# Reworked end of the feed-forward phase: final gate/up chunk, quantisation and down-projection order, output staging slots and final rows

A Trainium2 kernel in raw Bass, reviewed for correctness before it was run.

## The reference

~~~python
import numpy as np
import jax
import jax.numpy as jnp
def _softmax(x, axis=-1):
    return jax.nn.softmax(x, axis=axis)
def _gelu(x):
    return jax.nn.gelu(x, approximate=True)
def _silu(x):
    return jax.nn.silu(x)
def _sigmoid(x):
    return jax.nn.sigmoid(x)
def _layernorm(x, axis=-1, eps=1e-05):
    m = jnp.mean(x, axis=axis, keepdims=True)
    v = jnp.var(x, axis=axis, keepdims=True)
    return (x - m) / jnp.sqrt(v + eps)
def _scatter_add(tgt, idx, src, axis=0):
    return tgt.at[idx].add(src)
def _segment_sum(src, seg, n):
    return jax.ops.segment_sum(src, seg, n)
kernel_name = 'mk_xattn_ffn_d1_seqx_r2_3396af'
def setup_inputs(seed: int=0):
    np.random.seed(seed)
    _w = jnp.asarray
    def _rec_inputs():
        import jax
        import jax.numpy as jnp
        _rk = jax.random.key(seed)
        x = -0.000125 + 0.9999 * jax.random.normal(jax.random.fold_in(_rk, 1), (8, 512, 512), jnp.float32)
        _lenS = 512 - jax.random.randint(jax.random.fold_in(_rk, 7), (8,), 0, max(1, 512 // 4) + 1, jnp.int32)
        _lenS2 = 77 - jax.random.randint(jax.random.fold_in(_rk, 8), (8,), 0, max(1, 77 // 4) + 1, jnp.int32)
        _ctx_768P = jax.random.normal(jax.random.fold_in(_rk, 11), (8, 16, 384), jnp.float32)
        _ctx_768c = jax.random.dirichlet(jax.random.fold_in(_rk, 511), 0.3 * jnp.ones((16,), jnp.float32), (8, 77))
        _ctx_768t = jnp.einsum('bsk,bkd->bsd', _ctx_768c, _ctx_768P)
        _ctx_768t = _ctx_768t * jax.lax.rsqrt(jnp.mean(jnp.square(_ctx_768t)) + 1e-12) * 0.953939
        ctx_768 = 0.00272024 + 0.999456 * (_ctx_768t + 0.3 * jax.random.normal(jax.random.fold_in(_rk, 611), (8, 77, 384), jnp.float32))
        return (x, ctx_768)
    x, ctx_768 = _rec_inputs()
    def _L0_xattn_setup():
        import jax, jax.numpy as jnp
        import numpy as np
        QUERY_DIM = 512
        CONTEXT_DIM = 384
        HEADS = 8
        DIM_HEAD = 64
        INNER = HEADS * DIM_HEAD
        key = jax.random.key(seed)
        ks = jax.random.split(key, 7)
        B, S, L = (8, 2048, 77)
        x = jax.random.normal(ks[0], (B, S, QUERY_DIM), dtype=jnp.float32)
        context = jax.random.normal(ks[1], (B, L, CONTEXT_DIM), dtype=jnp.float32)
        Wq = jax.random.normal(ks[2], (QUERY_DIM, INNER), dtype=jnp.float32) * QUERY_DIM ** (-0.5)
        Wk = jax.random.normal(ks[3], (CONTEXT_DIM, INNER), dtype=jnp.float32) * CONTEXT_DIM ** (-0.5)
        Wv = jax.random.normal(ks[4], (CONTEXT_DIM, INNER), dtype=jnp.float32) * CONTEXT_DIM ** (-0.5)
        Wo = jax.random.normal(ks[5], (INNER, QUERY_DIM), dtype=jnp.float32) * INNER ** (-0.5)
        bo = jax.random.normal(ks[6], (QUERY_DIM,), dtype=jnp.float32) * 0.01
        return {'x': x, 'context': context, 'Wq': Wq, 'Wk': Wk, 'Wv': Wv, 'Wo': Wo, 'bo': bo}
    _L0_xattn_all = _L0_xattn_setup()
    _L0_xattn_in = {k: v for k, v in _L0_xattn_all.items() if k in ('Wq', 'Wk', 'Wv', 'Wo', 'bo')}
    del _L0_xattn_all
    def _L0_ffn_setup():
        import jax, jax.numpy as jnp
        import numpy as np
        QMAX = 127.0
        def _ste_round(v):
            return v + jax.lax.stop_gradient(jnp.round(v) - v)
        def _act_fake_quant(x, clip_factor):
            scale = jax.nn.sigmoid(clip_factor) * jnp.max(jnp.abs(x)) / QMAX
            return jnp.clip(_ste_round(x / scale), -QMAX - 1.0, QMAX) * scale
        def _weight_fake_quant(w):
            scale = jnp.max(jnp.abs(w), axis=1, keepdims=True) / QMAX
            return jnp.clip(_ste_round(w / scale), -QMAX - 1.0, QMAX) * scale
        key = jax.random.key(seed)
        k1, k2, k3, k4 = jax.random.split(key, 4)
        B, S, H, I = (8, 4096, 512, 1408)
        return {'x': jax.random.normal(k1, (B, S, H), dtype=jnp.float32), 'clip_x': jnp.full((1,), 4.0, dtype=jnp.float32), 'clip_down': jnp.full((1,), 4.0, dtype=jnp.float32), 'w_gate': jax.random.normal(k2, (I, H), dtype=jnp.float32) * 0.02, 'w_up': jax.random.normal(k3, (I, H), dtype=jnp.float32) * 0.02, 'w_down': jax.random.normal(k4, (H, I), dtype=jnp.float32) * 0.02}
    _L0_ffn_all = _L0_ffn_setup()
    _L0_ffn_in = {k: v for k, v in _L0_ffn_all.items() if k in ('clip_x', 'clip_down', 'w_gate', 'w_up', 'w_down')}
    del _L0_ffn_all
    return {'x': x, 'ctx_768': ctx_768, 'L0_xattn_Wq': _L0_xattn_in['Wq'], 'L0_xattn_Wk': _L0_xattn_in['Wk'], 'L0_xattn_Wv': _L0_xattn_in['Wv'], 'L0_xattn_Wo': _L0_xattn_in['Wo'], 'L0_xattn_bo': _L0_xattn_in['bo'], 'L0_ffn_clip_x': _L0_ffn_in['clip_x'], 'L0_ffn_clip_down': _L0_ffn_in['clip_down'], 'L0_ffn_w_gate': _L0_ffn_in['w_gate'], 'L0_ffn_w_up': _L0_ffn_in['w_up'], 'L0_ffn_w_down': _L0_ffn_in['w_down']}
def reference(x, ctx_768, L0_xattn_Wq, L0_xattn_Wk, L0_xattn_Wv, L0_xattn_Wo, L0_xattn_bo, L0_ffn_clip_x, L0_ffn_clip_down, L0_ffn_w_gate, L0_ffn_w_up, L0_ffn_w_down):
    import jax
    import jax.numpy as jnp
    def _L0_xattn_ref(x, context, Wq, Wk, Wv, Wo, bo):
        import jax, jax.numpy as jnp
        import numpy as np
        QUERY_DIM = 512
        CONTEXT_DIM = 384
        HEADS = 8
        DIM_HEAD = 64
        INNER = HEADS * DIM_HEAD
        B, S, _ = x.shape
        L = context.shape[1]
        scale = DIM_HEAD ** (-0.5)
        q = (x @ Wq).reshape(B, S, HEADS, DIM_HEAD).transpose(0, 2, 1, 3)
        k = (context @ Wk).reshape(B, L, HEADS, DIM_HEAD).transpose(0, 2, 1, 3)
        v = (context @ Wv).reshape(B, L, HEADS, DIM_HEAD).transpose(0, 2, 1, 3)
        attn = jnp.einsum('bhsd,bhld->bhsl', q, k) * scale
        attn = jax.nn.softmax(attn, axis=-1)
        out = jnp.einsum('bhsl,bhld->bhsd', attn, v)
        out = out.transpose(0, 2, 1, 3).reshape(B, S, INNER)
        return out @ Wo + bo
    def _L0_ffn_ref(x, clip_x, clip_down, w_gate, w_up, w_down):
        import jax, jax.numpy as jnp
        import numpy as np
        QMAX = 127.0
        def _ste_round(v):
            return v + jax.lax.stop_gradient(jnp.round(v) - v)
        def _act_fake_quant(x, clip_factor):
            scale = jax.nn.sigmoid(clip_factor) * jnp.max(jnp.abs(x)) / QMAX
            return jnp.clip(_ste_round(x / scale), -QMAX - 1.0, QMAX) * scale
        def _weight_fake_quant(w):
            scale = jnp.max(jnp.abs(w), axis=1, keepdims=True) / QMAX
            return jnp.clip(_ste_round(w / scale), -QMAX - 1.0, QMAX) * scale
        xq = _act_fake_quant(x, clip_x[0])
        gate = jnp.einsum('bsh,ih->bsi', xq, _weight_fake_quant(w_gate))
        up = jnp.einsum('bsh,ih->bsi', xq, _weight_fake_quant(w_up))
        h = _act_fake_quant(jax.nn.silu(gate) * up, clip_down[0])
        return jnp.einsum('bsi,hi->bsh', h, _weight_fake_quant(w_down))
    x = x + _L0_xattn_ref(_layernorm(x, axis=-1), ctx_768, L0_xattn_Wq, L0_xattn_Wk, L0_xattn_Wv, L0_xattn_Wo, L0_xattn_bo)
    x = x + _L0_ffn_ref(_layernorm(x, axis=-1), L0_ffn_clip_x, L0_ffn_clip_down, L0_ffn_w_gate, L0_ffn_w_up, L0_ffn_w_down)
    return x
_drawn_inputs = setup_inputs
def setup_inputs(seed=0):
    import zlib
    import numpy as np
    out = dict(_drawn_inputs(seed))
    spreads = {}
    factors = {'L0_xattn_bo': 4.982}
    for name, (base, spread) in spreads.items():
        noise = np.random.default_rng([zlib.crc32(name.encode()), seed]).standard_normal(out[name].shape)
        drawn = base * np.exp(spread * noise) if base else spread * noise
        out[name] = jnp.asarray(drawn.astype(out[name].dtype))
    for name, factor in factors.items():
        out[name] = (out[name] * factor).astype(out[name].dtype)
    return out
~~~

## The kernel before

This version passed the check below.

Parts that the change does not touch are left out, as marked.

~~~python
import concourse.bass as bass
from concourse import mybir
from contextlib import ExitStack
class Chain:
    def __init__(self, nc, ctx):
        self.nc, self.ctx = nc, ctx
        self.sems, self.count = {}, {}
        self.queue = {k: [] for k in ("pe", "act", "dve", "pool", "sp")}
        self.seen = {k: {} for k in self.queue}
    def add(self, engine, fn, waits=(), sig=None, by=1):
        need = []
        for tok in waits:
            if tok is None:
                continue
            name, value = tok
            if self.seen[engine].get(name, 0) < value:
                self.seen[engine][name] = value
                need.append((self.sems[name], value))
        sem = None
        if sig is not None:
            if sig not in self.sems:
                self.sems[sig] = self.ctx.enter_context(self.nc.semaphore(sig))
                self.count[sig] = 0
            sem = self.sems[sig]
            self.count[sig] += by
        self.queue[engine].append((need, fn, sem, by))
        return (sig, self.count[sig]) if sig is not None else None
    def dma(self, engine, out, in_, waits, sig):
        f32, f32r = mybir.dt.float32, mybir.dt.float32r
        out, in_ = (v.bitcast(f32) if v.dtype == f32r else v for v in (out, in_))
        return self.add(engine, lambda e: e.dma_start(out, in_), waits, sig, 16)
    def dma_turn(self, out, in_, waits, sig):
        return self.add("sp", lambda e: e.dma_start_transpose(out, in_), waits, sig, 16)
    def dma_add(self, out, in_, waits, sig):
        return self.add("pool", lambda e: e.dma_start(out, in_, accum_op=mybir.AluOpType.add), waits, sig, 16)
    def run(self, engine, e):
        for need, fn, sem, by in self.queue[engine]:
            for s, v in need:
                e.wait_ge(s, v)
            ins = fn(e)
            if sem is not None:
                ins.then_inc(sem, by)
class Tokens(dict):
    def get(self, key):
        return None if isinstance(key, int) and key < 0 else self[key]
def block_kernel(nc, x, xT, ctxT, Wq, Wk, Wv, Wo, bo, clip_x, clip_h, w_gate, w_up, w_down, out):
    f32, f32r, bf16 = mybir.dt.float32, mybir.dt.float32r, mybir.dt.bfloat16
    ALU, ACT, AX = mybir.AluOpType, mybir.ActivationFunctionType, mybir.AxisListType
    NB, L, H, D, I = 8, 77, 8, 512, 1408
    NT, NI = 32, 11
    HL = H * L
    MAGIC = 12582912.0
    EPS = 1e-5
    DEPTH = 6
    ctx = ExitStack()
    with ctx:
        c = Chain(nc, ctx)
        add, dma = c.add, c.dma
        def sb(stack, name, shape, dt=f32):
            return stack.enter_context(nc.sbuf_tensor(name, shape, dt))
        def dram(name, shape, dt):
            return nc.dram_tensor(name, shape, dt, kind="Internal").ap()
        vd = dram("v_halves", (NB * L, 2, D), f32)
        out_v = out.rearrange("(t p) d -> t p d", p=128)
        n2d = dram("n2_rows", (NT, 128, D), f32)
        wgud = dram("wgu_ints", (2 * I, D), bf16)
        wdd = dram("wd_ints", (D, I), bf16)
        hd = dram("h_spill", (2, 128, NI * 512), f32)
        identF = sb(ctx, "identF", [128, 128])
        identB = sb(ctx, "identB", [128, 128], bf16)
        ones = sb(ctx, "ones", [128, 128])
        bob = sb(ctx, "bob", [128, D])
        sdb = sb(ctx, "sdb", [128, D])
        r8 = sb(ctx, "r8", [128, NT])
        va = sb(ctx, "va", [128, NT])
        vb = sb(ctx, "vb", [128, NT])
        r2 = sb(ctx, "r2", [128, NT])
        mr2 = sb(ctx, "mr2", [128, NT])
        mhalf = sb(ctx, "mhalf", [128, 1])
        magic = sb(ctx, "magic", [128, 1])
        amx = sb(ctx, "amx", [128, NT])
        hmx = sb(ctx, "hmx", [128, NB * NI])
        mv1 = sb(ctx, "mv1", [128, NT, 2])
        mv2 = sb(ctx, "mv2", [128, NT, 2])
        bn1 = sb(ctx, "bn1", [128, 2, 6])
        bn2 = sb(ctx, "bn2", [128, 2, 6])
        wmx = sb(ctx, "wmx", [128, 26])
        wsc = sb(ctx, "wsc", [128, 26])
        wiv = sb(ctx, "wiv", [128, 26])
        fsc = sb(ctx, "fsc", [128, 22])
        mx8 = sb(ctx, "mx8", [128, 2, H])
        sm8 = sb(ctx, "sm8", [128, 2, H])
        rs8 = sb(ctx, "rs8", [128, 2, H])
        clips = sb(ctx, "clips", [128, 2])
        sge = sb(ctx, "sge", [128, 2])
        sgp = sb(ctx, "sgp", [128, 2])
        sg = sb(ctx, "sg", [128, 2])
        warm = sb(ctx, "warm", [1, 2])
        gcol = sb(ctx, "gcol", [128, 2])
        gtop = sb(ctx, "gtop", [128, 2])
        g2 = sb(ctx, "g2", [128, 2, 2])
        early = ExitStack()
        wqs = sb(early, "wqs", [128, 2, 4, D], f32r)
        xTr = sb(early, "xTr", [128, 4, 512])
        xTs = sb(early, "xTs", [128, 2, 4, 512], f32r)
        XR = 9
        xn = sb(early, "xn", [128, XR, D])
        wos = sb(early, "wos", [128, 2, 4, D], f32r)
        kst = sb(early, "kst", [128, NB, 4, 2 * L])
        setup = ExitStack()
        wkr = sb(setup, "wkr", [128, 3, D])
        ctr = sb(setup, "ctr", [128, 3, NB * L])
        wqr = sb(setup, "wqr", [128, 4, D])
        wks = sb(setup, "wks", [128, 2, 3, D], f32r)
# ... lines 115 to 118 left out
        wvs = sb(setup, "wvs", [128, 2, 3, D], f32r)
        cts = sb(setup, "cts", [128, 2, 3, NB * L], f32r)
        setup.close()
        late = ExitStack()
        UR = 3
        RR = 4
        P = sb(late, "P", [128, UR, HL])
        PN = sb(late, "PN", [128, 2, 640])
# ... lines 127 to 138 left out
        tail = ExitStack()
        wgu = sb(tail, "wgu", [128, 4 * 2 * I], bf16)
        n2b = sb(tail, "n2b", [128, 2, 4, D])
        qb = sb(tail, "qb", [128, 4, D], bf16)
        nT = sb(tail, "nT", [128, 2, 4, 4, 128], bf16)
        SR = 3
        sil = sb(tail, "sil", [128, SR, 512])
        wd = sb(tail, "wd", [128, NI, D], bf16)
        h = sb(tail, "h", [128, DEPTH, NI, 512])
        tail.close()
        QO = ctx.enter_context(nc.psum_tensor("QO", [128, 1024], f32))
        SP = ctx.enter_context(nc.psum_tensor("SP", [128, 1024], f32))
        PTP = ctx.enter_context(nc.psum_tensor("PTP", [128, 1024], f32))
        WOP = ctx.enter_context(nc.psum_tensor("WOP", [128, 512], f32))
        MI = ctx.enter_context(nc.psum_tensor("MI", [128, 512], f32))
        state = {"use": 0, "banks": [QO[:, 0:512], QO[:, 512:1024]], "free": [(), ()]}
        def three(ps, pairs):
            def fn(e):
                n = len(pairs)
                for i, (lh, ll, rh, rl) in enumerate(pairs):
                    e.matmul(ps, lh, rh, start=(i == 0), stop=False)
                    e.matmul(ps, lh, rl, start=False, stop=False)
                    m = e.matmul(ps, ll, rh, start=False, stop=(i == n - 1))
                return m
            return fn
        def qo_bank(pairs_of, width, rows, waits):
            at = state["use"] % len(state["banks"])
            state["use"] += 1
            bank = state["banks"][at][0:rows, 0:width]
            return at, bank, add("pe", three(bank, pairs_of), [*state["free"][at], *waits], "qo_mm")
        def qo_product(pairs_of, width, rows, waits, outs, out_waits):
            at, bank, t = qo_bank(pairs_of, width, rows, waits)
            for k, (view, hi, lo) in enumerate(outs(bank)):
                th = add("act", lambda e, a=hi, b=view: e.activation(a, b, ACT.Copy), [t, *out_waits],
                         "qo_hi")
                tl = add("dve", lambda e, a=lo, b=view, h_=hi: e.tensor_tensor(
                    a, b, h_.bitcast(f32), ALU.subtract), [th, *out_waits], "qo_lo")
                last = (th, tl)
            state["free"][at] = (last[1],)
            return last
        def copy(engine, dst, src, waits, sig):
# ... lines 180 to 188 left out
        def load_k(k):
            dma("sp", ctr[:, k, :], ctx_v[k], [], f"ld_k{k}")
            t_lk[k] = dma("act", wkr[:, k, :], wk_v[k], [], f"ld_k{k}")
        load_k(0)
        dma("sp", wqr[:, 0:2, :], wq_v[:, 0:2, :], [], "ld_wq")
        t_wq = dma("act", wqr[:, 2:4, :], wq_v[:, 2:4, :], [], "ld_wq")
        load_k(1)
        load_k(2)
        xT_v = xT.rearrange("(k p) n -> p k n", p=128)
        def load_xT(b, waits):
            return dma("sp", xTr[:, :, :], xT_v[:, :, b * 512:(b + 1) * 512], waits, "ld_xT")
        t_xT = {0: load_xT(0, [])}
        t_wv = dma("sp", wvr[:, :, :], Wv.rearrange("(k p) n -> p k n", p=128), [], "ld_wv")
        x_v = x.rearrange("(t p) d -> t p d", p=128)
        t_xn = Tokens()
        def load_xn(n, waits):
            t_xn[n] = dma("sp", xn[:, n % XR, :], x_v[n], waits, f"ld_xn{n % XR}")
        load_xn(0, [])
        t_wo = dma("sp", wor[:, :, :], Wo.rearrange("(k p) n -> p k n", p=128), [], "ld_wo")
        for n in range(1, 4):
            load_xn(n, [])
        t_bo = dma("sp", bob[:, :], bo.partition_broadcast(128), [], "ld_bo")
        dma("sp", clips[:, 0:1], clip_x.partition_broadcast(128), [], "ld_clip")
        t_clip = dma("sp", clips[:, 1:2], clip_h.partition_broadcast(128), [], "ld_clip")
        t_ones = add("pool", lambda e: e.memset(ones[:, :], 1.0), [], "c_one")
        t_kz = add("pool", lambda e: e.memset(kst[:, :, :, :], 0.0), [], "c_kz")
# ... lines 215 to 224 left out
        def split_k(k):
# ... lines 226 to 228 left out
            t_kw[k] = less("dve", wks[:, 1, k, :], wkr[:, k, :], wks[:, 0, k, :], [t_kh[k]], "sp_lo")
        k_banks = [QO[:, 0:512], QO[:, 512:1024], SP[:, 0:512], SP[:, 512:1024], PTP[:, 0:512],
                   PTP[:, 512:1024], MI[:, :], WOP[:, :]]
        def k_mm(m, k, which, waits):
            half, j = m // 4, m % 4
            s = slice(half * 308, half * 308 + 308)
            w = slice(j * 128, j * 128 + 128)
            def fn(e):
                for i in which:
                    r = e.matmul(k_banks[m][:, 0:308], wks[:, int(i == 1), k, w], cts[:, int(i == 2), k, s],
                                 start=(k == 0 and i == 0), stop=(k == 2 and i == 1))
                return r
            return add("pe", fn, waits, "qo_mm")
        def warm_up(e):
            for _ in range(12):
                m = e.matmul(WOP[:, 0:128], ones[:, :], ones[:, :], start=True, stop=True)
            return m
        add("pe", warm_up, [t_ones])
        split_k(0)
        wsum = [vst[:, 0, i, :].bitcast(f32) for i in range(2)]
# ... lines 249 to 253 left out
        for i, waits in ((0, [t_ch[0], t_kh[0]]), (2, [t_cl[0]]), (1, [t_kw[0]])):
            for m in range(7):
                k_mm(m, 0, (i,), waits)
        t_cs = add("pe", lambda e: e.matmul(WOP[:, :], ones[:, :], wsum[0], start=True, stop=True),
                   [t_ones, t_s1], "wq_sum")
        split_k(1)
# ... lines 260 to 263 left out
        def centre(k):
            t_wqc[k] = add("dve", lambda e: e.scalar_tensor_tensor(
                out=wqr[:, k, :], in0=WOP[:, :], scalar=-1.0 / D, in1=wqr[:, k, :],
                op0=ALU.mult, op1=ALU.add), [t_cs], "wq_c")
        def split_wq(k, engine):
            t_wqh[k] = copy("act", wqs[:, 0, k, :], wqr[:, k, :], [t_wqc[k]], "sp_hi")
            if engine is not None:
                t_wql[k] = less(engine, wqs[:, 1, k, :], wqr[:, k, :], wqs[:, 0, k, :], [t_wqh[k]],
                                "wq_lo_" + engine)
# ... lines 273 to 277 left out
        def k_out(m):
            half, j = m // 4, m % 4
            b4 = slice(4 * half, 4 * half + 4)
            for g, engine in enumerate(("act", "act" if m == 0 else "dve")):
                t_kl[m, g] = copy(engine, kst[64 * g:64 * g + 64, b4, j, L * g:L * g + L],
                                  k_banks[m][64 * g:64 * g + 64, 0:308].rearrange("p (b l) -> p b l", b=4),
# ... lines 284 to 313 left out
        def v_rows(r):
            m = min(128, NB * L - r * 128)
            w = slice(r * 128, r * 128 + m)
            pairs = [(cts[:, 0, k, w], cts[:, 1, k, w], wvs[:, 0, k, :], wvs[:, 1, k, :])
                     for k in range(3)]
            last = qo_product(pairs, 512, m, [t_wvl, t_ctxl], lambda bank: [
                (bank, vst[0:m, r % 2, 0, :], vst[0:m, r % 2, 1, :])], [t_v.get(r - 2)])
            t_v[r] = dma("sp", vd[r * 128:r * 128 + m], vst[0:m, r % 2], list(last), f"st_v{r % 2}")
        t_qh, t_S, t_sub, t_PT, t_PV, t_pl, t_Wo = [Tokens() for _ in range(7)]
        t_vb, t_exp, t_norm, t_r8, t_xb, t_x1, t_x1s, t_n2, t_n2s, t_am, t_mv2, t_r2 = [
            Tokens() for _ in range(12)]
        t_ph = Tokens()
# ... lines 326 to 329 left out
        def split_lo(b, k, engine="pool"):
            t = less(engine, xTs[:, 1, k, :], xTr[:, k, :], xTs[:, 0, k, :], [t_xhs[b, k]],
                     "xT_lo_" + engine)
            t_xTs[b] = [u for u in (t_xTs[b] if b in t_xTs else []) if u[0] != t[0]] + [t]
        def q_chunk(b, m):
            w = slice(m * 128, m * 128 + 128)
            pairs = [(wqs[:, 0, k, w], wqs[:, 1, k, w], xTs[:, 0, k, :], xTs[:, 1, k, :])
                     for k in range(4)]
            if (b, m) == (0, 0):
                at, bank = 0, state["banks"][0]
                state["use"] = 1
                for k in range(4):
                    def fn(e, k=k):
                        e.matmul(bank, pairs[k][0], pairs[k][2], start=(k == 0), stop=False)
                        e.matmul(bank, pairs[k][0], pairs[k][3], start=False, stop=False)
                        return e.matmul(bank, pairs[k][1], pairs[k][2], start=False, stop=(k == 3))
                    t_qh[b, m] = add("pe", fn, [*state["free"][0], t_wql[k], t_xl[k]], "qo_mm")
            else:
                at, bank, t_qh[b, m] = qo_bank(pairs, 512, 128, [t_wql[2], t_wql[3], *t_xTs[b]])
# ... lines 349 to 353 left out
        def load_vb(b):
            waits = [t_v[(b * L + L - 1) // 128], t_v[b * L // 128], t_PV.get(b - 1), t_vb["zero"]]
            for half in range(2):
                c0 = half * 64
# ... lines 358 to 451 left out
        def PV(b, j):
# ... lines 453 to 458 left out
            hi, lo = os_[:, 0, j, :], os_[:, 1, j, :]
            waits = [t_Wo.get(4 * b - 1)] + t_flat
            th = add("act", lambda e: e.activation(hi, bank, ACT.Copy), [t_PV[b], *waits], "qo_hi")
            t_oss[b, j] = add("dve", lambda e: e.tensor_tensor(lo, bank, hi.bitcast(f32), ALU.subtract),
# ... lines 463 to 532 left out
        W_ORDER = [*range(22)]
# ... lines 534 to 608 left out
        DEFER = (1, 2)
        def attend(s):
# ... lines 611 to 661 left out
            elif t < 3:
                if t == 1 and b + 1 < NB and s != 1:
                    q_chunk(b + 1, t)
                when("s", S, s + 1)
# ... lines 666 to 675 left out
                when("w", w_inverse, s - 1)
                if b + 1 < NB:
                    if t == 2 or s == 1:
                        q_chunk(b + 1, t)
                    if t == 2:
# ... lines 681 to 699 left out
                when("wo", second_stats, s - 5)
                if t == 2 and 1 <= b and b + 2 < NB:
                    for k in range(4):
                        split_hi(b + 2, k)
# ... lines 704 to 708 left out
                if t not in DEFER:
                    PT_low(s)
            else:
                when("s", S, s + 1)
                when("s", soft_max, s + 1)
                if s > 3:
                    PT_low(s - 1)
                else:
                    v_rows(4)
                    PT(s)
# ... lines 719 to 722 left out
                when("s", soft_exp, s + 1)
                if s > 3 and b + 2 < NB:
                    split_lo(b + 2, 3, "dve")
                when("wo", wo, s - 5)
# ... lines 727 to 752 left out
            when("s", soft_norm, s + 1)
            more = t == 2 and b + 2 < NB
            if more:
                for k in range(2 if s == 2 else 3):
                    split_lo(b + 2, k)
                when("w", w_integer, s - 1)
            else:
                when("w", w_integer, s - 1)
                if t != 0:
# ... lines 762 to 764 left out
            if more:
                when("wo", second_scale, s - 5)
                when("x", first_scale, s + 3)
                when("x", first_bias, s + 3)
            if t == 3 and 1 <= b and b + 2 < NB:
                q_chunk(b + 2, 0)
            if s == 0:
# ... lines 772 to 775 left out
        def load_n2(b, waits):
            for tt in range(4):
                t_nl[b, tt] = dma("sp", n2b[:, b % 2, tt, :], n2d[4 * b + tt], waits, f"ld_n2b{b % 2}{tt}")
        def load_wgu(k):
            c.dma_turn(wgu[:, :].rearrange("p (k n) -> p k n", k=4)[:, k, :], wgud[:, k * 128:k * 128 + 128],
                     [t_qh[7, 3], t_ws[24], t_ws[25]], "ld_wgu")
        def last_batch():
# ... lines 783 to 857 left out
        for s in range(28):
# ... lines 859 to 861 left out
            if s == 3:
                t_flat = [t_v[4], t_v[3], t_wol, ("qo_mm", c.count["qo_mm"])]
            if s == 27:
                load_wgu(0)
                load_wgu(1)
        last_batch()
        t_wgu = ("ld_wgu", c.count["ld_wgu"])
        gone = [t_S[31], t_q[7]]
        for r in range(4):
            dgt = wraw[:, 0, r * 128:r * 128 + 128]
            t_dg = add("act", lambda e, r=r, dgt=dgt: e.activation(dgt, identF[:, :], ACT.Identity,
                                                                   scale=wsc[:, 22 + r:23 + r]),
                       [t_idF, t_wsc[25], t_wb[24], t_wb[25]], "dg")
        for n in range(28, NT):
# ... lines 876 to 880 left out
            second_scale(n)
            for at in {28: (24, 25), 29: (26, 27), 30: (28,), 31: (29, 30)}[n]:
                largest(at)
            if n == 30:
                load_n2(0, gone + [t_n2s[tt] for tt in range(4)])
        add("act", lambda e: e.activation(warm[:, :], sge[0:1, :], ACT.Silu), [t_sge], "warm")
        last_normed(31)
        largest(31)
        load_n2(1, gone + [t_n2s[4 + tt] for tt in range(4)])
        def spread_scale(e):
            for r in range(4):
                m = e.matmul(QO[:, 512 + r * 128:640 + r * 128], ones[:, :], wraw[:, 0, r * 128:r * 128 + 128],
                             start=True, stop=True)
            return m
        t = add("pe", spread_scale, [t_dg, t_oss[7, 1]], "sd_mm")
        t_sdb = copy("act", sdb[:, :], QO[:, 512:1024], [t], "sdb")
        def keep_clock(n):
            def fn(e):
                for _ in range(n):
                    m = e.matmul(WOP[:, 0:128], ones[:, :], ones[:, :], start=True, stop=True)
                return m
            add("pe", fn, [t_x1[30]])
        def whole_scale(which, src, diag, diag_waits, waits, ahead, behind):
            keep_clock(ahead)
            a = add("dve", lambda e: e.tensor_reduce(gcol[:, which:which + 1], src, AX.X, ALU.max), waits,
                    "g_col")
            a = add("dve", lambda e: e.tensor_scalar_mul(diag, identF[:, :], gcol[:, which:which + 1]),
                    [a, *diag_waits], "g_dg")
            a = add("pe", lambda e: e.matmul(MI[:, 0:128], ones[:, :], diag, start=True, stop=True),
                    [a], "g_mm")
            keep_clock(behind)
            a = add("dve", lambda e: e.reduce_max(gtop[:, which:which + 1], MI[:, 0:128], AX.X), [a],
                    "g_top")
            a = add("dve", lambda e: e.tensor_scalar(g2[:, which, 0:1], gtop[:, which:which + 1],
                                                     sg[:, which:which + 1], 1.0 / 127.0, ALU.mult,
                                                     ALU.mult), [a, t_sg], "g_out")
            return add("dve", lambda e: e.reciprocal(g2[:, which, 1:2], g2[:, which, 0:1]), [a], "g_out")
        t_g1 = whole_scale(0, amx[:, :], wraw[:, 1, 0:128], [t_wb[25], t_ws[25]],
                           [("amx", c.count["amx"])], 14, 14)
        flown = [t_x1s[n] for n in range(28, 32)] + [t_n2s[n] for n in range(28, 32)]
        t_wdl = c.dma_turn(wd[:, :, :], wdd, flown + [t_g1, t_sdb, t_ws[24], t_ws[25]], "ld_wd")
        PB = PTP[:, :].bitcast(bf16)
        t_q1, t_q2, t_qt, t_nT, t_g, t_u, t_sil, t_h, t_hm = [Tokens() for _ in range(9)]
        t_qd = Tokens()
        t_xy = Tokens()
        def quant_y(b, tt):
            v = n2b[:, b % 2, tt, :]
            if b == 0 and tt == 0:
                t_xy[4 * b + tt] = add("dve", lambda e: e.tensor_scalar(
                    v, v, g2[:, 0, 1:2], MAGIC, ALU.mult, ALU.add), [t_nl[b, tt], t_g1], "x_y0")
            else:
                t_xy[4 * b + tt] = add("act", lambda e: e.activation(
                    v, v, ACT.Identity, bias=magic[:, :], scale=g2[:, 0, 1:2]), [t_nl[b, tt], t_g1], "x_y")
        def quant_top(b, tt):
            n = 4 * b + tt
            t_q1[n] = add("dve", lambda e: e.tensor_scalar(qb[:, tt, :], n2b[:, b % 2, tt, :], -MAGIC,
                                                           127.0, ALU.add, ALU.min),
                          [t_xy[n], t_qt.get(n - 4), t_g1], "x_q")
        def quant_low(b, tt):
            n = 4 * b + tt
            t_qd[n] = add("dve", lambda e: e.tensor_scalar_max(qb[:, tt, :], qb[:, tt, :], -128.0),
                          [t_q1[n]], "x_q2")
        def turn(b, tt, engine="act"):
            n = 4 * b + tt
            def fn(e):
                for k in range(4):
                    m = e.transpose(PB[:, (n % 2) * 1024 + k * 128:(n % 2) * 1024 + k * 128 + 128],
                                    qb[:, tt, k * 128:k * 128 + 128], identB[:, :])
                return m
            t_qt[n] = add("pe", fn, [t_qd[n], t_nT.get(n - 2)], "x_tr")
            t_nT[n] = copy(engine, nT[:, b % 2, tt, :, :],
                           PB[:, (n % 2) * 1024:(n % 2) * 1024 + 512].rearrange("p (k c) -> p k c", k=4),
                           [t_qt[n], t_u.get((b - 2) * NI + NI - 1), t_g1],
                           "x_T_" + engine)
        def turn_group(b):
            t = c.dma_turn(nT[:, b % 2].rearrange("p t k c -> p (t k) c"), qb[:, :, :].rearrange("p t d -> p (t d)"),
                           [t_qd[4 * b + 3], t_u.get((b - 2) * NI + NI - 1)], "x_turn")
            for tt in range(4):
                t_qt[4 * b + tt] = t_nT[4 * b + tt] = t
        def ffn(b, ic):
            n = b * NI + ic
            wv_ = wgu[:, :].rearrange("p (k n) -> p k n", k=4)
            gp = QO[:, (n % 2) * 512:(n % 2) * 512 + 512]
            up = SP[:, (n % 2) * 512:(n % 2) * 512 + 512]
            def prod(ps, col):
                def fn(e):
                    for k in range(4):
                        m = e.matmul(ps, wv_[:, k, col:col + 128], nT[:, b % 2, :, k, :], start=(k == 0),
                                     stop=(k == 3))
                    return m
                return fn
            if n > 1:
                t_g[n] = add("pe", prod(gp, ic * 128), [t_nT[4 * b + 2], t_nT[4 * b + 3], t_sil[n - 2]], "g_mm1")
                t_u[n] = add("pe", prod(up, I + ic * 128), [t_h[n - 2]], "u_mm")
            t_sil[n] = add("act", lambda e: e.activation(sil[:, n % SR, :], gp, ACT.Silu,
                                                         scale=fsc[:, ic:ic + 1]),
                           [t_g[n], t_fs, t_h.get(n - SR)], "silu")
            hv = h[:, b % DEPTH, ic, :]
            t_h[n] = add("dve", lambda e: e.scalar_tensor_tensor(
                out=hv, in0=up, scalar=fsc[:, 11 + ic:12 + ic], in1=sil[:, n % SR, :], op0=ALU.mult,
                op1=ALU.mult), [t_u[n], t_sil[n], t_sp.get(b - DEPTH)] + (flown if b == 4 else []), "h")
            t_hm[n] = add("dve", lambda e: e.tensor_reduce(hmx[:, n:n + 1], hv, AX.X, ALU.max,
                                                           apply_absolute_value=True), [t_h[n]], "hmx")
        def first_rows(tt):
            wv_ = wgu[:, :].rearrange("p (k n) -> p k n", k=4)
            w = slice(tt * 128, tt * 128 + 128)
            for ic in range(2):
                for bank, col, into in ((QO, ic * 128, t_g), (SP, I + ic * 128, t_u)):
                    def fn(e, bank=bank, col=col, ic=ic):
                        for k in range(4):
                            m = e.matmul(bank[:, ic * 512:ic * 512 + 512][:, w], wv_[:, k, col:col + 128],
                                         nT[:, 0, tt, k, :], start=(k == 0), stop=(k == 3))
                        return m
                    into[ic] = add("pe", fn, [t_nT[tt], t_wgu, t_sdb], "g_mm1" if into is t_g else "u_mm")
        t_sp = Tokens()
        for tt in (0, 1, 2):
            quant_y(0, tt)
        for tt in (0, 1, 2):
            quant_top(0, tt)
            quant_low(0, tt)
        turn(0, 0, "act")
        turn(0, 1, "dve")
        first_rows(0)
        quant_y(0, 3)
        turn(0, 2, "act")
        first_rows(1)
        quant_top(0, 3)
        quant_low(0, 3)
        turn(0, 3, "dve")
        t_fs = add("dve", lambda e: e.tensor_scalar_mul(fsc[:, :], wsc[:, 0:22], g2[:, 0, 0:1]),
                   [t_g1], "fsc")
        first_rows(2)
        first_rows(3)
        for b in range(NB):
            for ic in range(NI):
                ffn(b, ic)
                if b + 1 < NB and ic in (0, 2, 4, 6):
                    quant_y(b + 1, ic // 2)
                    quant_top(b + 1, ic // 2)
                    quant_low(b + 1, ic // 2)
                if b + 1 < NB and ic == 6:
                    turn_group(b + 1)
            if b + 2 < NB:
                load_n2(b + 2, [t_q1[4 * b + 3]] + [t_n2s[4 * (b + 2) + tt] for tt in range(4)])
            if b < 2:
                t_sp[b] = dma("sp", hd[b], h[:, b, :, :].rearrange("p k n -> p (k n)"),
                              [t_h[b * NI + NI - 1]], f"st_h{b}")
        t_g2 = whole_scale(1, hmx[:, :], bob[:, 0:128], [t_am[31]], [("hmx", c.count["hmx"])], 8, 14)
        hq = wgu[:, :].rearrange("p (r k n) -> p r k n", r=2, k=NI)
        xo = n2b[:, :, :, :].rearrange("p a t n -> p (a t) n")
        order = [2, 3, 4, 5, 6, 7, 0, 1]
        where = {b: b % DEPTH for b in range(2, 8)}
        where[0], where[1] = 2, 3
        t_back, t_hy, t_hq, t_dn, t_om, t_oa, t_xl1, t_os = [Tokens() for _ in range(8)]
        LAST = (30, 31)
        def load_x1(m):
            n = 4 * order[m // 4] + m % 4
            t_xl1[m] = dma("sp", xo[:, 6 + m - LAST[0], :], out_v[n], [t_x1s[n], t_q1[31]], f"ld_x1b{m}")
        for m in LAST:
            load_x1(m)
        parts_of, done, halfway = {}, {}, []
        def quant_h(i, p):
            b = order[i]
            k0, k1 = parts_of[i][p]
            hv = h[:, where[b], k0:k1, :]
            qv = hq[:, i % 2, k0:k1, :]
            if i == 0 and p == 0:
                a = add("dve", lambda e: e.tensor_scalar(hv, hv, g2[:, 1, 1:2], MAGIC, ALU.mult, ALU.add),
                        [t_g2], "h_y0")
            else:
                a = add("act", lambda e: e.activation(hv, hv, ACT.Identity, bias=magic[:, :],
                                                      scale=g2[:, 1, 1:2]),
                        [t_g2] + ([t_back[b, p]] if b < 2 else []), "h_y")
            a = add("dve", lambda e: e.tensor_scalar(qv, hv, -MAGIC, 127.0, ALU.add, ALU.min),
                    [a, t_dn.get(4 * (i - 2) + 3)], "h_q")
            finish_h()
            halfway.append((i, p, qv, a))
        def finish_h():
            if halfway:
                i, p, qv, a = halfway.pop()
                done[i, p] = add("dve", lambda e: e.tensor_scalar_max(qv, qv, -128.0), [a], "h_q2")
        def load_h(i, p):
            k0, k1 = parts_of[NB - 1][p]
            t_back[i, p] = dma("sp", h[:, where[i], k0:k1, :].rearrange("p k n -> p (k n)"),
                               hd[i][:, k0 * 512:k1 * 512], [done[i, len(parts_of[i]) - 1], t_sp[i]],
                               f"ld_h{i}{p}")
        down_bank = [QO[:, 0:512], QO[:, 512:1024], SP[:, 0:512], SP[:, 512:1024], PTP[:, 0:512],
                     PTP[:, 512:1024], WOP[:, :], MI[:, :]]
        def down_part(i, tt, p):
            m = 4 * i + tt
            ps = down_bank[m % 8]
            k0, k1 = parts_of[i][p]
            def fn(e):
                for k in range(k0, k1):
                    mm = e.matmul(ps, hq[:, i % 2, k, tt * 128:tt * 128 + 128], wd[:, k, :],
                                  start=(k == 0), stop=(k == NI - 1))
                return mm
            t_dn[m] = add("pe", fn, [done[i, p], t_wdl, t_om.get(m - 8), t_g2], "dn_mm")
        def down_out(i, tt):
            m = 4 * i + tt
            n = 4 * order[i] + tt
            ps = down_bank[m % 8]
            t_dn[m] = ("dn_mm", c.count["dn_mm"]) if i else t_dn[m]
            so = m % 6
            t_om[m] = add("dve", lambda e: e.tensor_tensor(xo[:, so, :], ps, sdb[:, :], ALU.mult),
                          [t_dn[m], t_sds, t_os.get(m - 6), t_q1[31]], "o_m")
            if m in LAST:
                t_oa[m] = add("dve", lambda e: e.tensor_tensor(xo[:, so, :], xo[:, so, :], xo[:, 6 + m - LAST[0], :],
                                                               ALU.add), [t_om[m], t_xl1[m]], "o_a")
                t_os[m] = dma("sp", out_v[n], xo[:, so, :], [t_oa[m]], f"st_p{m % 6}")
            else:
                t_os[m] = c.dma_add(out_v[n], xo[:, so, :], [t_om[m], t_x1s[n]], f"st_o{m % 6}")
        for i in range(NB):
            parts_of[i] = [(k, k + 1) for k in range(NI)] if i == 0 else [(0, 3), (3, 6), (6, 9),
                                                                                  (9, 11)]
        for p in range(NI):
            quant_h(0, p)
            if p == 0:
                t_sds = add("dve", lambda e: e.tensor_scalar_mul(sdb[:, :], sdb[:, :], g2[:, 1, 0:1]),
                            [t_g2, t_sdb], "sds")
        quant_h(1, 0)
        for p in range(NI):
            for tt in range(4):
                down_part(0, tt, p)
        quant_h(1, 1)
        for i in range(NB):
            for tt in range(4):
                if i + 1 < NB and (i > 0 or tt < 2):
                    quant_h(i + 1, tt if i else tt + 2)
                    if (i, tt) == (0, 1) or (i > 0 and tt == 3):
                        finish_h()
                if i > 0:
                    for p in range(4):
                        down_part(i, tt, p)
                down_out(i, tt)
                if 1 <= i <= 4 and tt % 2 == 1:
                    load_h((i - 1) // 2, 2 * ((i - 1) % 2) + tt // 2)
        every = [(k, v) for k, v in c.count.items() if k.startswith("st_")]
        c.add("sp", lambda e: None, every)
        block = ctx.enter_context(nc.Block())
        @block.sync
        def _(e):
            c.run("sp", e)
        @block.gpsimd
        def _(e):
            c.run("pool", e)
        @block.scalar
        def _(e):
            c.run("act", e)
        @block.vector
        def _(e):
            c.run("dve", e)
        @block.tensor
        def _(e):
            c.run("pe", e)
def kernel(**inputs):
    import numpy as np
    import concourse.bacc as bacc
    from concourse import mybir as mb
# ... lines 1140 to 1151 left out
    args = [nc.dram_tensor(k, a.shape, mb.dt.from_np(a.dtype), kind="ExternalInput").ap()
            for k, a in arrays.items()]
    args.append(nc.dram_tensor("out_0", (4096, 512), mb.dt.float32, kind="ExternalOutput").ap())
    block_kernel(nc, *args)
# ... lines 1156 to 1158 left out
~~~

## The change

The change shortens the serial stretches around the second global scale and at the end of the kernel. The last gate/up chunk is computed in two 256-column halves, so that SiLU, the product and the maximum of the first half overlap the matmuls of the second. The residual rows for the last two outputs move into the idle `sil` buffer, which gives output staging eight slots instead of six. The down-projection runs part-major for more batches, and the last row tile is also split in two halves so that its scaling, addition and store overlap.

~~~diff
--- before.py
+++ after.py
@@ -78,9 +78,9 @@
         mr2 = sb(ctx, "mr2", [128, NT])
         mhalf = sb(ctx, "mhalf", [128, 1])
         magic = sb(ctx, "magic", [128, 1])
         amx = sb(ctx, "amx", [128, NT])
-        hmx = sb(ctx, "hmx", [128, NB * NI])
+        hmx = sb(ctx, "hmx", [128, NB * NI + 1])
         mv1 = sb(ctx, "mv1", [128, NT, 2])
         mv2 = sb(ctx, "mv2", [128, NT, 2])
         bn1 = sb(ctx, "bn1", [128, 2, 6])
         bn2 = sb(ctx, "bn2", [128, 2, 6])
@@ -915,9 +915,9 @@
                                                      sg[:, which:which + 1], 1.0 / 127.0, ALU.mult,
                                                      ALU.mult), [a, t_sg], "g_out")
             return add("dve", lambda e: e.reciprocal(g2[:, which, 1:2], g2[:, which, 0:1]), [a], "g_out")
         t_g1 = whole_scale(0, amx[:, :], wraw[:, 1, 0:128], [t_wb[25], t_ws[25]],
-                           [("amx", c.count["amx"])], 14, 14)
+                           [("amx", c.count["amx"])], 20, 14)
         flown = [t_x1s[n] for n in range(28, 32)] + [t_n2s[n] for n in range(28, 32)]
         t_wdl = c.dma_turn(wd[:, :, :], wdd, flown + [t_g1, t_sdb, t_ws[24], t_ws[25]], "ld_wd")
         PB = PTP[:, :].bitcast(bf16)
         t_q1, t_q2, t_qt, t_nT, t_g, t_u, t_sil, t_h, t_hm = [Tokens() for _ in range(9)]
@@ -980,8 +980,32 @@
                 out=hv, in0=up, scalar=fsc[:, 11 + ic:12 + ic], in1=sil[:, n % SR, :], op0=ALU.mult,
                 op1=ALU.mult), [t_u[n], t_sil[n], t_sp.get(b - DEPTH)] + (flown if b == 4 else []), "h")
             t_hm[n] = add("dve", lambda e: e.tensor_reduce(hmx[:, n:n + 1], hv, AX.X, ALU.max,
                                                            apply_absolute_value=True), [t_h[n]], "hmx")
+        def last_chunk():
+            n, b, ic = NB * NI - 1, NB - 1, NI - 1
+            wv_ = wgu[:, :].rearrange("p (k n) -> p k n", k=4)
+            for half in range(2):
+                w = slice(half * 256, half * 256 + 256)
+                gp = QO[:, (n % 2) * 512:(n % 2) * 512 + 512][:, w]
+                up = SP[:, (n % 2) * 512:(n % 2) * 512 + 512][:, w]
+                for ps, col, into in ((gp, ic * 128, t_g), (up, I + ic * 128, t_u)):
+                    def fn(e, ps=ps, col=col, half=half):
+                        for k in range(4):
+                            m = e.matmul(ps, wv_[:, k, col:col + 128], nT[:, b % 2, 2 * half:2 * half + 2, k, :],
+                                         start=(k == 0), stop=(k == 3))
+                        return m
+                    into[n] = add("pe", fn, [t_nT[4 * b + 3], t_sil[n - 2], t_h[n - 2]],
+                                  "g_mm1" if into is t_g else "u_mm")
+                sv = sil[:, n % SR, w]
+                t_sil[n] = add("act", lambda e, sv=sv, gp=gp: e.activation(sv, gp, ACT.Silu, scale=fsc[:, ic:ic + 1]),
+                               [t_g[n], t_h[n - SR]], "silu")
+                hv = h[:, b % DEPTH, ic, w]
+                t_h[n] = add("dve", lambda e, hv=hv, up=up, sv=sv: e.scalar_tensor_tensor(
+                    out=hv, in0=up, scalar=fsc[:, 11 + ic:12 + ic], in1=sv, op0=ALU.mult, op1=ALU.mult),
+                             [t_u[n], t_sil[n], t_sp[b - DEPTH]], "h")
+                t_hm[n] = add("dve", lambda e, hv=hv, at=n + half: e.tensor_reduce(
+                    hmx[:, at:at + 1], hv, AX.X, ALU.max, apply_absolute_value=True), [t_h[n]], "hmx")
         def first_rows(tt):
             wv_ = wgu[:, :].rearrange("p (k n) -> p k n", k=4)
             w = slice(tt * 128, tt * 128 + 128)
             for ic in range(2):
@@ -1012,8 +1036,11 @@
         first_rows(2)
         first_rows(3)
         for b in range(NB):
             for ic in range(NI):
+                if (b, ic) == (NB - 1, NI - 1):
+                    last_chunk()
+                    continue
                 ffn(b, ic)
                 if b + 1 < NB and ic in (0, 2, 4, 6):
                     quant_y(b + 1, ic // 2)
                     quant_top(b + 1, ic // 2)
@@ -1034,9 +1061,9 @@
         t_back, t_hy, t_hq, t_dn, t_om, t_oa, t_xl1, t_os = [Tokens() for _ in range(8)]
         LAST = (30, 31)
         def load_x1(m):
             n = 4 * order[m // 4] + m % 4
-            t_xl1[m] = dma("sp", xo[:, 6 + m - LAST[0], :], out_v[n], [t_x1s[n], t_q1[31]], f"ld_x1b{m}")
+            t_xl1[m] = dma("sp", sil[:, m - LAST[0], :], out_v[n], [t_x1s[n], t_h[NB * NI - 1]], f"ld_x1b{m}")
         for m in LAST:
             load_x1(m)
         parts_of, done, halfway = {}, {}, []
         def quant_h(i, p):
@@ -1054,8 +1081,10 @@
             a = add("dve", lambda e: e.tensor_scalar(qv, hv, -MAGIC, 127.0, ALU.add, ALU.min),
                     [a, t_dn.get(4 * (i - 2) + 3)], "h_q")
             finish_h()
             halfway.append((i, p, qv, a))
+            if (i, p) == (0, NI - 1) or i == 1:
+                finish_h()
         def finish_h():
             if halfway:
                 i, p, qv, a = halfway.pop()
                 done[i, p] = add("dve", lambda e: e.tensor_scalar_max(qv, qv, -128.0), [a], "h_q2")
@@ -1075,22 +1104,41 @@
                     mm = e.matmul(ps, hq[:, i % 2, k, tt * 128:tt * 128 + 128], wd[:, k, :],
                                   start=(k == 0), stop=(k == NI - 1))
                 return mm
             t_dn[m] = add("pe", fn, [done[i, p], t_wdl, t_om.get(m - 8), t_g2], "dn_mm")
+        def down_last(tt):
+            at = {}
+            for half, ps in ((0, down_bank[7]), (1, down_bank[3])):
+                w = slice(256 * half, 256 * half + 256)
+                def fn(e, ps=ps, w=w):
+                    for k in range(NI):
+                        mm = e.matmul(ps[:, w], hq[:, (NB - 1) % 2, k, tt * 128:tt * 128 + 128], wd[:, k, w],
+                                      start=(k == 0), stop=(k == NI - 1))
+                    return mm
+                t = add("pe", fn, [done[NB - 1, 3], t_om[23], t_om[27]], "dn_mm")
+                at[half] = ps[:, w], w, t
+            return at
         def down_out(i, tt):
             m = 4 * i + tt
             n = 4 * order[i] + tt
             ps = down_bank[m % 8]
-            t_dn[m] = ("dn_mm", c.count["dn_mm"]) if i else t_dn[m]
-            so = m % 6
+            so = m % 8
+            if m == 31:
+                for half, (view, w, t) in down_last(tt).items():
+                    a = add("dve", lambda e, view=view, w=w: e.tensor_tensor(xo[:, so, w], view, sdb[:, w], ALU.mult),
+                            [t, t_sds, t_os[m - 8]], "o_m")
+                    a = add("dve", lambda e, w=w: e.tensor_tensor(xo[:, so, w], xo[:, so, w], sil[:, 1, w], ALU.add),
+                            [a, t_xl1[m]], "o_a")
+                    t_os[m] = dma("sp", out_v[n][:, w], xo[:, so, w], [a], "st_p1")
+                return
             t_om[m] = add("dve", lambda e: e.tensor_tensor(xo[:, so, :], ps, sdb[:, :], ALU.mult),
-                          [t_dn[m], t_sds, t_os.get(m - 6), t_q1[31]], "o_m")
+                          [t_dn[m], t_sds, t_os.get(m - 8), t_q1[31]], "o_m")
             if m in LAST:
-                t_oa[m] = add("dve", lambda e: e.tensor_tensor(xo[:, so, :], xo[:, so, :], xo[:, 6 + m - LAST[0], :],
+                t_oa[m] = add("dve", lambda e: e.tensor_tensor(xo[:, so, :], xo[:, so, :], sil[:, 0, :],
                                                                ALU.add), [t_om[m], t_xl1[m]], "o_a")
-                t_os[m] = dma("sp", out_v[n], xo[:, so, :], [t_oa[m]], f"st_p{m % 6}")
+                t_os[m] = dma("sp", out_v[n], xo[:, so, :], [t_oa[m]], "st_p0")
             else:
-                t_os[m] = c.dma_add(out_v[n], xo[:, so, :], [t_om[m], t_x1s[n]], f"st_o{m % 6}")
+                t_os[m] = c.dma_add(out_v[n], xo[:, so, :], [t_om[m], t_x1s[n]], f"st_o{m % 8}")
         for i in range(NB):
             parts_of[i] = [(k, k + 1) for k in range(NI)] if i == 0 else [(0, 3), (3, 6), (6, 9),
                                                                                   (9, 11)]
         for p in range(NI):
@@ -1098,19 +1146,32 @@
             if p == 0:
                 t_sds = add("dve", lambda e: e.tensor_scalar_mul(sdb[:, :], sdb[:, :], g2[:, 1, 0:1]),
                             [t_g2, t_sdb], "sds")
         quant_h(1, 0)
-        for p in range(NI):
-            for tt in range(4):
-                down_part(0, tt, p)
+        PART_MAJOR = 3
+        def down_parts(i):
+            for p in range(len(parts_of[i])):
+                for tt in range(4):
+                    down_part(i, tt, p)
+        down_parts(0)
         quant_h(1, 1)
         for i in range(NB):
+            if 0 < i < PART_MAJOR:
+                down_parts(i)
+            if 0 < i < PART_MAJOR:
+                for p in range(3):
+                    quant_h(i + 1, p)
             for tt in range(4):
-                if i + 1 < NB and (i > 0 or tt < 2):
-                    quant_h(i + 1, tt if i else tt + 2)
-                    if (i, tt) == (0, 1) or (i > 0 and tt == 3):
+                if i == 0 and tt < 2:
+                    quant_h(1, tt + 2)
+                if 0 < i < PART_MAJOR and tt == 2:
+                    quant_h(i + 1, 3)
+                    finish_h()
+                if PART_MAJOR <= i < NB - 1:
+                    quant_h(i + 1, tt)
+                    if tt == 3:
                         finish_h()
-                if i > 0:
+                if i >= PART_MAJOR and (i, tt) != (NB - 1, 3):
                     for p in range(4):
                         down_part(i, tt, p)
                 down_out(i, tt)
                 if 1 <= i <= 4 and tt % 2 == 1:
~~~

## The check

The check is the build for the chip, then a run in the instruction-level simulator with its race detector on. The run must end, and the outputs must be finite and agree with the reference within bounds. The ways it can end:

A. it passes
B. a data race: two accesses to the same memory (SBUF, PSUM or DRAM) that nothing orders, a PSUM bank conflict among them
C. a semaphore race: a wait that different increments can meet, or an increment or clear that is not ordered with a wait and can change what the wait sees
D. deadlock or hang: instructions wait on each other for ever, whether the build finds the cycle, the simulator stops, or the run times out
E. NaN or inf turns up in an output or on the way
F. wrong values: finite, but they differ from the reference by more than the check allows
G. a read of memory that was never written or still holds another tile's data, or an access out of bounds
H. the build refuses the kernel: no space, an operand or instruction that the hardware rules do not allow, or a check of the builder such as low-precision accumulation
I. the chip stops the program with an error

## The review, before the run

**Final gate/up chunk (`last_chunk`), PSUM.** Here n = 87, so `gp` is `QO[:, 512:1024][:, w]` and `up` is `SP[:, 512:1024][:, w]`. Both halves of the gate therefore lie in one 2 KiB bank, and both halves of the up product lie in another.

The PE order is g0, u0, g1, u1. Every one of these waits only on `[t_nT[4 * b + 3], t_sil[n - 2], t_h[n - 2]]`, that is, on chunk 85. Nothing makes g1 wait for the SiLU of half 0, and nothing makes u1 wait for the half-0 product.

- ACT reads QO bank 1, columns 0–255, once g0 has signalled. PE may at that time write columns 256–511 of the same bank on all four quadrants.
- DVE reads SP bank 1, columns 0–255, in `scalar_tensor_tensor`, while u1 may write columns 256–511.

The bytes are disjoint, but the bank × quadrant is the same. The Trainium skill, "PSUM — Partial Sum Buffer", says that such a pair collides even at disjoint columns and must be guarded by bank.

The times overlap too. At the warm clock u0 takes about 4 × 107 = 430 ns. A 256-column SiLU from PSUM takes roughly 360 ns plus its pointer scale and the semaphore latency, so g1 begins near its end. The DVE product needs about 390 ns and starts only after that SiLU, so it runs into u1, which starts about 850 ns after g0.

The old `ffn` kept each bank exclusive: g waits for `t_sil[n - 2]` and u for `t_h[n - 2]`. `down_last` also puts its halves in two banks, `down_bank[7]` and `down_bank[3]`. `last_chunk` is the only visible place where a bank is written while another engine may still read it.

**Written-bits.** The `start=True` of half 1 clears the bank's bits after half 0's group has closed. The data stay, as in `first_rows` and `spread_scale`. This is safe.

**hmx.** There are 89 columns. Columns 0–86 come from `ffn`, and 87 and 88 come from the halves. The `hmx` count is 89 and `whole_scale` waits for it, so there is no unwritten read.

**SBUF space.** The `tail` set needs 203,776 bytes per partition, on top of about 7.8 KB of constants. That is under 208 KiB, though the hidden `late` set cannot be summed. The extra column can shift later addresses, and the transposing DMAs want 32-byte alignment. Whether the allocator pads is not visible, so a small risk remains.

**sil as the residual buffer.** `load_x1` waits for `t_h[87]`, which is count 89 of `h`. By then every SiLU write and every product read of the three slots is complete. Rows 30 and 31 use slots 0 and 1, matching the reads.

**Output slots.** `xo` has 2 × 4 = 8 slots. Reuse waits for `t_os.get(m - 8)`, so each `st_o` semaphore has one DMA in flight. The two `st_p1` stores are awaited only at their total of 32. First use waits for `t_q1[31]`.

**Down order.**
- i = 0 finishes its last part at once, and i = 1 finishes every part at once, so `done` exists before `down_parts(0)` and `down_parts(1)`.
- For i = 1 and 2, parts 0–2 of the next batch are quantised before the outputs and part 3 at tt = 2, followed by `finish_h()`.
- From i = 3, one part is quantised per tt and the last is flushed at tt = 3.
- `hq` reuse waits for `t_dn[4*(i-2)+3]`, which is PE's last read in either order.
- Dropping the `dn_mm` count override is harmless, since `t_dn[m]` already holds the last part's token.
- No cycle appears between DVE, PE, ACT and the `load_h` transfers.

**down_last.** Banks 7 and 3 are released by `t_om[23]` and `t_om[27]`. `done[7,3]` covers the earlier parts through DVE order. Shapes and column slices agree.

**keep_clock.** Six more matmuls go to the same WOP region under the same wait.

**Numerics.** The products, maxima and rounding are unchanged.

The place that deserves the least trust is the pair of half-bank groups in `last_chunk`.

Chances: A 35%, B 52%, C 2%, D 2%, E 1%, F 2%, G 1%, H 4%, I 1%.

Forecast: B

## The result

The version failed with a data race.

~~~text
PsumBankConflict: PSUM bank conflict (core 0): Activation READ(QO) and the earlier PE WRITE(QO) both use PSUM bank 1, partitions 0-31, and nothing orders them: the earlier instruction is PE instruction #2189 and engine Activation is only synchronized with PE instructions through #2181. Two engines may not access one 2048-byte PSUM bank within the same 32-partition quadrant at the same time, reads included and whether or not their bytes overlap (here partitions 0-127 on PE and 0-127 on Activation): the bank is one single-ported RAM per partition and the hardware does not arbitrate. On trn2 the NEFF runs to completion and NRT reports TRAINIUM_NC_ERROR_TYPE_PSUM_COLLISION (NRT_EXEC_COMPLETED_WITH_ERR, code 1004), a colliding read can return corrupted data and a colliding Activation or DVE write is mostly dropped; measured for every pairing of a PE write, an Activation read or write and a DVE read or write in one block, clean across quadrants and across banks. Order the two with a semaphore wait, or put them on different banks. (neuron-cc's scheduler fences such pairs, in a pass concourse does not run; Tile serializes the accesses to each PSUM bank.)
Prior Instruction I-6918 :  PE Matmult out=[dt.float32@QO_set+768:[[1024, 128], [1, 256]]] in=[dt.bfloat16@nT_set+3456:[[4096, 128], [512, 2], [1, 128]], dt.bfloat16@wgu_set+9728:[[11264, 128], [1, 128]]] start_tensor_calc=False stop_tensor_calc=True tile_size=(128, 128) tile_position=(0, 0)  update:S[g_mm1]++1
Current Instruction I-2224 : ACT Activation wait:S[h]>=85 out=[dt.float32@sil_set:[[1536, 128], [1, 256]]] in=[dt.float32@QO_set+512:[[1024, 128], [1, 256]], 0, dt.float32@fsc_set+10:[[22, 128], [1, 1]], 0] func=ActivationFunctionType.Silu  update:S[silu]++1
~~~

## The repair

A later version passed the same check. Against the failing version:

~~~diff
--- before.py
+++ after.py
@@ -980,27 +980,28 @@
                 out=hv, in0=up, scalar=fsc[:, 11 + ic:12 + ic], in1=sil[:, n % SR, :], op0=ALU.mult,
                 op1=ALU.mult), [t_u[n], t_sil[n], t_sp.get(b - DEPTH)] + (flown if b == 4 else []), "h")
             t_hm[n] = add("dve", lambda e: e.tensor_reduce(hmx[:, n:n + 1], hv, AX.X, ALU.max,
                                                            apply_absolute_value=True), [t_h[n]], "hmx")
         def last_chunk():
             n, b, ic = NB * NI - 1, NB - 1, NI - 1
             wv_ = wgu[:, :].rearrange("p (k n) -> p k n", k=4)
             for half in range(2):
                 w = slice(half * 256, half * 256 + 256)
-                gp = QO[:, (n % 2) * 512:(n % 2) * 512 + 512][:, w]
-                up = SP[:, (n % 2) * 512:(n % 2) * 512 + 512][:, w]
+                at = (n % 2) * 512
+                gp = QO[:, at:at + 256] if half else PTP[:, 0:256]
+                up = SP[:, at:at + 256] if half else PTP[:, 512:768]
                 for ps, col, into in ((gp, ic * 128, t_g), (up, I + ic * 128, t_u)):
                     def fn(e, ps=ps, col=col, half=half):
                         for k in range(4):
                             m = e.matmul(ps, wv_[:, k, col:col + 128], nT[:, b % 2, 2 * half:2 * half + 2, k, :],
                                          start=(k == 0), stop=(k == 3))
                         return m
-                    into[n] = add("pe", fn, [t_nT[4 * b + 3], t_sil[n - 2], t_h[n - 2]],
+                    into[n] = add("pe", fn, [t_nT[4 * b + 3], t_nT[3]] + ([t_sil[n - 2], t_h[n - 2]] if half else []),
                                   "g_mm1" if into is t_g else "u_mm")
                 sv = sil[:, n % SR, w]
                 t_sil[n] = add("act", lambda e, sv=sv, gp=gp: e.activation(sv, gp, ACT.Silu, scale=fsc[:, ic:ic + 1]),
                                [t_g[n], t_h[n - SR]], "silu")
                 hv = h[:, b % DEPTH, ic, w]
                 t_h[n] = add("dve", lambda e, hv=hv, up=up, sv=sv: e.scalar_tensor_tensor(
                     out=hv, in0=up, scalar=fsc[:, 11 + ic:12 + ic], in1=sv, op0=ALU.mult, op1=ALU.mult),
                              [t_u[n], t_sil[n], t_sp[b - DEPTH]], "h")
                 t_hm[n] = add("dve", lambda e, hv=hv, at=n + half: e.tensor_reduce(
~~~

## Which parts matter

Each of these was run through the same check:

- only the part of the repair at lines 989 to 990 (from `gp = QO[:, (n % 2) * 512:(n % 2) * 512 + 512][:, w]`) of the failing version: passed the check
- only the part of the repair at lines 997 to 997 (from `into[n] = add("pe", fn, [t_nT[4 * b + 3], t_sil[n - 2], t_h[n - 2]],`) of the failing version: failed with a data race, as before

## Why

**The fault.** In `last_chunk`, n = 87, so both halves take their gate output from `gp = QO[:, (n % 2) * 512:(n % 2) * 512 + 512][:, w]`. Half 0 gets QO columns 512–767 and half 1 gets columns 768–1023. A 2048-byte bank holds 512 fp32 columns, so both lie in the message's "PSUM bank 1". The `up` line splits one SP bank in the same way.

All four products carry the same waits, `[t_nT[4 * b + 3], t_sil[n - 2], t_h[n - 2]]`, which concern chunk 85 and the transposed input. PE therefore runs g0, u0, g1, u1 with nothing in between. The half-0 SiLU waits for g0, but g1 does not wait for that SiLU.

**The message, decoded.**
- The PE matmul writes `QO_set+768`, 256 columns. Its `nT_set+3456` is 2048 (b % 2 = 1) + 2 × 512 (half 1) + 3 × 128 (k = 3). Its `wgu_set+9728` is 3 × 2816 + 1280. It is the last matmul of g1.
- The activation reads `QO_set+512` and writes `sil_set` at slot 87 % 3 = 0. It is the half-0 SiLU. Its `S[h]>=85` is `t_h[n - SR]`, that is `t_h[84]`.
- Each product has four matmuls. If #2181 is the end of g0, then u0 is #2182–2185 and g1 is #2186–2189, which matches the two numbers printed.

So the activation is ordered after g0 only, while g1 writes the same bank and the same quadrants. The columns are disjoint, but the conflict is judged by bank and quadrant.

The SP bank has the same pattern: u1 writes it while DVE may still read the half-0 product's input. The message names only QO, and no run tested SP alone.

**The repair.** The new `gp` and `up` lines, with the `at` they use, put half 0 in `PTP[:, 0:256]` and `PTP[:, 512:768]`, which are two separate banks. Half 1 stays in QO bank 1 and SP bank 1. PE now fills QO and SP while ACT and DVE read PTP. That is a cure, since the two halves share no bank any longer, and the overlap stays possible. The run with lines 989 to 990 alone passed, so these lines decide.

PTP is free at that point. Its last users before this are the batch-0 transposes, and PE already waited for every copy out of them through `t_nT[tt]` in `first_rows`. Later batches go through `turn_group`, a DMA into `nT`. The later down-projection use of PTP waits for `t_g2`, which follows every half-0 read through `hmx`.

**The line that does not matter.** Line 997 alone failed as before. It adds `t_nT[3]`, which PE had already waited for in `first_rows(3)`, so `seen` drops it. It also removes `t_sil[n - 2]` and `t_h[n - 2]` from half 0, which no longer touches QO and SP once the banks have moved. That lets half 0 start sooner and does nothing against this conflict. With the banks unmoved, it also takes away half 0's protection against chunk 85's reads.

**Not settled.** Whether SP would have been reported after a cure of QO only was not run. Making g1 wait for the half-0 SiLU and u1 for the half-0 product would also order the pairs, at the cost of part of the overlap; not run.

## On a chip

Yes, wherever the accesses overlap in time: the tool message and the Trainium skill, "PSUM — Partial Sum Buffer", both say the hardware does not arbitrate such a pair, that the run ends with error 1004, and that a colliding read can return wrong data. Here that could put wrong gate values into the last chunk's SiLU. No chip run of this kernel is shown.

## The review in hindsight

The review was right in letter and place. The deciding step was to list the waits of all four products and see that each "waits only on" tokens of chunk 85 and the transposed input, and then to count by bank rather than by column. Comparing with `ffn`, where each bank is written only after its reader's token, confirmed that the guard had been lost.

One flaw is real. The review weighed the QO pair by a time estimate, "so g1 begins near its end", which makes that pair look marginal, and it rested the stronger overlap on the DVE product and u1. The tool reported the ACT and QO pair, with g1's last write as the earlier instruction, and its ground was that "nothing orders them". The missing edge was already enough. The 35% left for a pass was too much once no wait in the code could order the pair.

## What to carry to other kernels

When one PSUM bank's work is split into halves so that evacuation overlaps the next matmuls, give each half its own bank or make the second matmul wait for the first half's reader. Disjoint columns do not help, because the conflict unit is the bank and the 32-partition quadrant. For each PE write, in a newly chosen bank as well, look for a wait, direct or through other waits, on the last ACT access and the last DVE access of that bank. If one is missing, timing estimates do not make it safe.
